# A change to a kernel

A Trainium2 kernel in raw Bass. Each change is traced through the code before it is run; then its result is given, and at the end why.

## The inputs

From the reference program:

~~~python
kernel_name = 'mk_early_fusion_d2_tok_img512_r4_c8302d'
~~~

The reference program's inputs, by name, type and shape:

~~~text
x: float32 [32, 3, 224, 224]
txt: float32 [32, 128, 128]
L0_tok_w: float32 [128, 768]
L0_tok_b: float32 [128]
L0_attn_W_q: float32 [128, 128]
L0_attn_W_k: float32 [128, 128]
L0_attn_W_v: float32 [128, 128]
L0_attn_W_o: float32 [128, 128]
L0_attn_ln_gamma: float32 [128]
L0_attn_ln_beta: float32 [128]
L0_ffn_gate_w: float32 [64, 128]
L0_ffn_w1: float32 [64, 128, 128]
L0_ffn_w3: float32 [64, 128, 128]
L0_ffn_w2: float32 [64, 128, 128]
L0_ffn_sw1: float32 [128, 352]
L0_ffn_sw3: float32 [128, 352]
L0_ffn_sw2: float32 [352, 128]
L1_attn_expand: float32 [128, 544]
L1_attn_project: float32 [256, 128]
L1_attn_position_bias_mult: float32 []
L1_ffn_gate_w: float32 [8, 128]
L1_ffn_w1: float32 [8, 512, 128]
L1_ffn_w2: float32 [8, 128, 512]
L1_ffn_w3: float32 [8, 512, 128]
L1_ffn_sw1: float32 [512, 128]
L1_ffn_sw2: float32 [128, 512]
~~~

## The kernel

This version passes the check below. Parts that the changes do not touch are left out, as marked.

~~~python
from contextlib import ExitStack
import numpy as np
import concourse.bass as bass
from concourse import mybir
F32 = mybir.dt.float32
BF16 = mybir.dt.bfloat16
I32 = mybir.dt.int32
U32 = mybir.dt.uint32
ALU = mybir.AluOpType
ACT = mybir.ActivationFunctionType
AX = mybir.AxisListType
D = 128
B = 32
TOK = 324
TT = 3
R = TOK // TT
NP = 196
KC = 6
NH = 8
HD = 16
# ... lines 21 to 25 left out
SK = NB * HD
NEG = -1.0e30
def wait(eng, sem, value):
    if isinstance(value, int) and value <= 0:
        return
    eng.wait_ge(sem, value)
# ... lines 32 to 58 left out
class Phase:
    def __init__(self, nc, name):
        self.nc, self.name, self.ctx, self.sems = nc, name, ExitStack(), []
    def sb(self, name, shape, dt=F32):
        return self.ctx.enter_context(self.nc.sbuf_tensor(f"{self.name}_{name}", shape, dt))
    def ps(self, name, shape, dt=F32):
        return self.ctx.enter_context(self.nc.psum_tensor(f"{self.name}_{name}", shape, dt))
# ... lines 66 to 80 left out
def constants(nc, g):
    with Phase(nc, "const") as ph:
        s_set = ph.sem("set")
        with nc.Block() as block:
            @block.gpsimd
            def _(pool):
                pool.memset(g.minus_half[:], -0.5).then_inc(s_set, 1)
                pool.memset(g.ident[:], 0.0).then_inc(s_set, 1)
                pool.wait_ge(s_set, 2)
                pool.affine_select(out=g.ident[:], in_=g.ident[:], compare_op=ALU.not_equal, fill=1.0, base=0,
                                   pattern=[[-1, 128]], channel_multiplier=1).then_inc(s_set, 1)
                pool.wait_ge(s_set, 3)
                pool.tensor_copy(g.ident16[:], g.ident[:]).then_inc(s_set, 1)
def embed(nc, g, d):
    U = 4
    with Phase(nc, "emb") as ph:
# ... lines 97 to 107 left out
        part = [[ph.sb(f"{n}part{j}", [D, 3, TOK], BF16) for j in range(U)] for n in "qk"]
        rest = [[ph.sb(f"{n}rest{j}", [D, TOK]) for j in range(U)] for n in "qk"]
        vone = [ph.sb(f"v_{j}", [R, TT, NH, 2 * HD]) for j in range(U)]
# ... lines 111 to 120 left out
        s_turned, s_xnT = ph.sem("turned"), ph.sem("xnT_written")
# ... lines 122 to 127 left out
        LOAD, PATCH, LN, PR = 0, 2, 3, 4
        with nc.Block() as block:
# ... lines 130 to 163 left out
            def _(pe):
                pe.wait_ge(s_w, 96)
                def body(m, j):
# ... lines 167 to 187 left out
                    if a:
                        wait(pe, s_xn, 3 * a.i + 3)
                        wait(pe, s_xnT, a.i)
                        for t in range(TT):
                            mm = nc.tensor.transpose(psT[:, t * R:(t + 1) * R], xn[a.j][:, t, :], g.ident[0:R, 0:R])
# ... lines 193 to 195 left out
            def _(dve):
                dve.wait_ge(s_w, 96)
                dve.wait_ge(s_txt, 32)
                def body(m, j):
                    a = lagged(m, j, LN, U)
                    if a:
# ... lines 202 to 204 left out
                        for t in range(TT):
                            nc.vector.tensor_scalar(xn[a.j][:, t, :], g.h[:, bass.ds(a.i * TT + t, 1), :].rearrange("p o e -> p (o e)"),
                                                    mv[a.j][:, t, 0:1], rstd[a.j][:, t:t + 1], ALU.subtract, ALU.mult).then_inc(s_xn, 1)
# ... lines 208 to 232 left out
            def _(act):
                def body(m, j):
                    a = lagged(m, j, PR, U)
                    if a:
# ... lines 237 to 245 left out
                        nc.scalar.copy(vone[a.j][:, :, :, 0:HD],
                                       psV[0:R, 0:TT * D].rearrange("p (t h e) -> p t h e", t=TT, h=NH)).then_inc(s_vone, 1)
# ... lines 248 to 254 left out
            def _(pool):
# ... lines 256 to 265 left out
                def body(m, j):
# ... lines 267 to 278 left out
                    if proj:
                        parts(proj, 1)
                        wait(pool, s_xn, 3 * proj.i + 3)
                        pool.tensor_tensor(tile_of(g.h, proj.i), tile_of(g.h, proj.i), beta[:].unsqueeze(1).broadcast_to([R, TT, D]), ALU.add).then_inc(s_beta, 1)
# ... lines 283 to 286 left out
        self.I = chunks * 128
# ... lines 288 to 298 left out
SPARE = TOK
# ... lines 300 to 326 left out
    for lo in range(which.start, which.stop, 4):
        at = group * FFN0.E + lo
        _, starts = nc.values_load_multi_w_load_instructions(
            g.first[0:1, at:at + 4], engines=[kind],
            min_val=0, max_val=64 * CAP - 128, skip_runtime_bounds_check_because="a count from zero on top of the expert's first row")
        for start in starts:
            eng.dma_start(d["xs0"][group][bass.ds(start, 128), :], g.zero[:]).then_inc(done, 16)
# ... lines 334 to 339 stand in the diff
        k_st = [ph.sb(f"k_stack{j}", [SK + 2, NH, TOK], BF16) for j in range(U)]
        vone = [ph.sb(f"v_{j}", [R, TT, NH, 2 * HD]) for j in range(U)]
        xn = [ph.sb(f"xn{j}", [R, TT * D]) for j in range(U)]
        wo = ph.sb("wo", [D, D])
        gamma = ph.sb("gamma", [R, D])
        gate = ph.sb("gate", [D, E])
        before = ph.sb("before", [R, R], BF16)
        ones = ph.sb("ones", [R, 128], BF16)
        eps = ph.sb("eps", [R, 1])
        negmax = [ph.sb(f"negmax{j}", [R, TT, NH]) for j in range(2)]
        mpart = [ph.sb(f"mpart{j}", [R, TT, 2 * NH], BF16) for j in range(2)]
        mT = [ph.sb(f"mT{j}", [2 * NH, TOK], BF16) for j in range(2)]
        probs = [ph.sb(f"probs{n}", [R, 4, TT, TOK]) for n in range(2)]
        recip = ph.sb("recip", [R, TT, 4])
        mixed = [ph.sb(f"mixed{j}", [128, 2, TOK]) for j in range(2)]
        ctxv = [ph.sb(f"context{j}", [R, TT, D]) for j in range(2)]
# ... lines 356 to 369 left out
        mask = [ph.sb(f"mask{j}", [R, TT, E], BF16) for j in range(2)]
        rank = ph.sb("rank", [R, TT, E])
        posf = ph.sb("posf", [R, TT * K])
        pos = [ph.sb(f"pos{j}", [R, TT * K], I32) for j in range(2)]
        rows = [ph.sb(f"rows{j}", [128, D]) for j in range(V)]
        rpos = [ph.sb(f"rpos{j}", [128, K], I32) for j in range(V)]
        psN = ph.ps("psN", [128, TT, 512])
        psS = ph.ps("psS", [128, TT, 512])
        psO = ph.ps("psO", [128, 512])
        psM = ph.ps("psM", [128, 512])
        psB = psN[:, :, SPARE:SPARE + 128]
        psMax = psM[:, :].bitcast(BF16)[0:2 * NH, 0:TOK]
        psG = psM[0:R, 0:TT * E].rearrange("p (t e) -> p t e", e=E)
        psR = psG
        psC = psM[:, TT * E:TT * E + E]
        s_w, s_set, s_ones = ph.sem("weights_in"), ph.sem("constants_set"), ph.sem("ones_set")
        s_qk, s_vin, s_xn, s_mout, s_min = ([ph.sem(f"{n}{j}") for j in range(U)] for n in ("qk_in", "v_in", "xn_in", "max_out", "max_in"))
        s_scored, s_max, s_scoredT, s_exp, s_mixed = (ph.sem(n) for n in ("scored", "max", "scoredT", "exp", "mixed"))
        s_heads, s_back = ph.sem("heads_copied"), ph.sem("heads_turned")
        s_mp, s_mturn, s_mT = ph.sem("max_parts"), ph.sem("max_turned"), ph.sem("maxT_written")
        s_recip, s_ctx, s_cturn, s_ctxT = (ph.sem(n) for n in ("recip", "context", "context_turned", "contextT"))
        s_out, s_y, s_z, s_zg, s_h = (ph.sem(n) for n in ("projected", "y", "normalised", "scaled", "h_added"))
        s_stats, s_mv, s_ln, s_rstd, s_shift = ([ph.sem(f"{n}{k}") for k in range(2)] for n in ("stats", "mv", "log", "rstd", "shift"))
        s_xr, s_turned, s_xrT, s_gated, s_logits = (ph.sem(n) for n in ("xr_written", "turned", "xrT_written", "gated", "logits"))
        s_top, s_where, s_expert, s_rep, s_mask = (ph.sem(n) for n in ("top", "where", "expert", "replaced", "mask"))
        s_rankps, s_rank, s_count = ph.sem("rank_multiplied"), ph.sem("rank_written"), ph.sem("counts_added")
# ... lines 396 to 402 left out
        TURNS = B + PICK + 1
# ... lines 404 to 407 left out
        with nc.Block() as block:
            @block.sync
            def _(sp):
# ... lines 411 to 413 left out
                for n in range(TURNS):
                    a = of(n, LOAD)
                    if a is not None:
                        wait(sp, s_scoredT, NH * (a - U + 1))
                        for st, parts, src in ((q_st, QPART, d["q_parts"]), (k_st, KPART, d["k_parts"])):
                            for r, part in enumerate(parts):
                                sp.dma_start(st[a % U][r * HD:(r + 1) * HD, :, :], src[a, :, :, part, :].rearrange("h e t -> e h t")).then_inc(s_qk[a % U], 16)
# ... lines 421 to 428 left out
                    a = of(n, MAXT)
                    if a is not None:
                        wait(sp, s_mixed, 2 * (a - U + 1))
                        sp.dma_start(vone[a % U][:], d["vone"][a]).then_inc(s_vin[a % U], 16)
                        wait(sp, s_y, a - U + 1)
                        sp.dma_start(xn[a % U][:], d["xn"][a].rearrange("p t e -> p (t e)")).then_inc(s_xn[a % U], 16)
                        sp.wait_ge(s_mT, a + 1)
# ... lines 436 to 438 left out
                    a = of(n, NORM)
# ... lines 440 to 442 left out
                    a = of(n, PICK)
# ... lines 444 to 446 left out
                    a = of(n, NORM)
# ... lines 448 to 452 left out
                    a = of(n, PICK)
# ... lines 454 to 457 left out
                    for t in range(NG - 1):
                        part = n - (LAST[t] + PICK + 1)
# ... lines 460 to 487 left out
            def _(pe):
# ... lines 489 to 491 left out
                def mix(a, half):
                    pe.wait_ge(s_exp, NH * a + 4 * half + 4)
                    wait(pe, s_heads, 2 * a + half)
                    for c in range(TT):
                        for r in range(4):
                            mm = nc.tensor.matmul(psO[32 * r:32 * r + 32, 0:TOK], vone[a % U][:, c, 4 * half + r, :], probs[half][:, r, c, :],
                                                  start=(c == 0), stop=(c == TT - 1), tile_position=(0, 32 * r))
                    mm.then_inc(s_mixed, 1)
                for n in range(TURNS):
                    score, mx, mixi, out, norm, pick = (of(n, lag) for lag in (SCORE, MAXT, MIX, OUT, NORM, PICK))
                    for k in range(NH):
                        if mixi is not None:
                            if k == 0:
                                pe.wait_ge(s_min[mixi % U], 16 * (mixi // U + 1))
                                pe.wait_ge(s_vin[mixi % U], 16 * (mixi // U + 1))
                            wait(pe, s_exp, NH * mixi + k)
                            for c in range(TT):
                                mm = nc.tensor.matmul(psS[0:R, c, 0:TOK], k_st[mixi % U][:, k, c * R:(c + 1) * R],
                                                      q_st[mixi % U][:, k, :], start=True, stop=True)
                            mm.then_inc(s_scoredT, 1)
                        if mixi is not None and k == 5:
# ... lines 513 to 528 stand in the diff
                                wait(pe, s_max, TT * (NH * score + k - 1) + t + 1)
                                nc.tensor.matmul(psN[0:R, t, 0:TOK], q_st[score % U][0:SK, k, t * R:(t + 1) * R],
                                                 k_st[score % U][0:SK, k, :], start=True, stop=True).then_inc(s_scored, 1)
                        if mx is not None and k == 1:
                            pe.wait_ge(s_mp, 2 * mx + 2)
                            wait(pe, s_logits, min(mx - 3, B))
                            for t in range(TT):
                                mm = nc.tensor.transpose(psMax[:, t * R:(t + 1) * R], mpart[mx % 2][:, t, :], g.ident16[0:R, 0:R])
                            mm.then_inc(s_mturn, 1)
                        if pick is not None and k == 2:
                            pe.wait_ge(s_mask, pick + 1)
                            wait(pe, s_rank, pick)
                            wait(pe, s_mT, min(pick + PICK - MAXT + 1, B))
                            for t in range(TT):
                                for p in range(t):
                                    nc.tensor.matmul(psR[:, t, :], ones[:, 0:R], mask[pick % 2][:, p, :], start=(p == 0), stop=False)
                                nc.tensor.matmul(psR[:, t, :], before[:], mask[pick % 2][:, t, :], start=(t == 0), stop=True)
                            wait(pe, s_count, pick)
                            for t in range(TT):
                                mm = nc.tensor.matmul(psC, ones[:], mask[pick % 2][:, t, :], start=(t == 0), stop=(t == TT - 1))
                            mm.then_inc(s_rankps, 1)
                        if out is not None and k == 4:
                            pe.wait_ge(s_ctx, 2 * out + 2)
                            wait(pe, s_count, out - 1)
                            wait(pe, s_mT, min(out + OUT - MAXT + 1, B))
                            for t in range(TT):
                                mm = nc.tensor.transpose(psM[:, t * R:(t + 1) * R], ctxv[out % 2][:, t, :], g.ident[0:R, 0:R])
                            mm.then_inc(s_cturn, 1)
                        if out is not None and k == 5:
                            pe.wait_ge(s_ctxT, out + 1)
                            for t in range(TT):
                                mm = nc.tensor.matmul(psM[0:R, t * D:(t + 1) * D], ctxT[out % 2][:, t * R:(t + 1) * R], wo[:],
                                                      start=True, stop=True)
                            mm.then_inc(s_out, 1)
                        if norm is not None and k == 6:
                            pe.wait_ge(s_xr, TT * (norm + 1))
                            wait(pe, s_y, min(norm + 2, B))
                            wait(pe, s_count, norm)
                            for t in range(TT):
                                mm = nc.tensor.transpose(psM[:, t * R:(t + 1) * R], xr[norm % 2][:, t, :], g.ident[0:R, 0:R])
                            mm.then_inc(s_turned, 1)
                        if norm is not None and k == 7:
                            pe.wait_ge(s_xrT, norm + 1)
                            wait(pe, s_logits, norm)
# ... lines 573 to 576 left out
            def _(act):
                nc.scalar.preload_act_table_set("natural_log_exp_and_others")
                act.wait_ge(s_set, 5 + NG)
                def heads(a, half):
                    act.wait_ge(s_mixed, 2 * a + half + 1)
                    wait(act, s_back, 2 * (a - 1))
                    nc.scalar.copy(mixed[a % 2][:, half, :], psO[:, 0:TOK]).then_inc(s_heads, 1)
# ... lines 584 to 591 left out
                for n in range(TURNS):
                    mx, mixi, out, norm, pick = (of(n, lag) for lag in (MAXT, MIX, OUT, NORM, PICK))
                    for k in range(NH):
                        if mixi is not None:
                            act.wait_ge(s_scoredT, NH * mixi + k + 1)
# ... lines 597 to 607 left out
                        if mx is not None and k == 1:
                            act.wait_ge(s_mturn, mx + 1)
                            if mx >= 2:
                                act.wait_ge(s_mout[(mx - 2) % U], 16 * ((mx - 2) // U + 1))
                            nc.scalar.copy(mT[mx % 2][:], psMax).then_inc(s_mT, 1)
                        if norm is not None and k == 3:
                            rstd_of(1, norm)
                        if out is not None and k == 4:
                            act.wait_ge(s_cturn, out + 1)
                            wait(act, s_out, out - 1)
                            nc.scalar.copy(ctxT[out % 2][:], psM[:, 0:TOK]).then_inc(s_ctxT, 1)
# ... lines 619 to 627 left out
                        if norm is not None and k == 6:
# ... lines 629 to 631 left out
                            nc.scalar.copy(xrT[norm % 2][:], psM[:, 0:TOK]).then_inc(s_xrT, 1)
                        if out is not None and k == 7:
                            rstd_of(0, out)
                        if norm is not None and k == 7:
# ... lines 636 to 638 left out
                            nc.scalar.copy(logits[norm % 2][:], psG).then_inc(s_logits, 1)
            @block.vector
            def _(dve):
# ... lines 642 to 654 left out
                def shift_of(q, a):
                    dve.wait_ge(s_rstd[q], a + 1)
                    wait(dve, s_z if q == 0 else s_xr, TT * a)
                    nc.vector.scalar_tensor_tensor(shift[q][:], mv[q][:, :, 0], -1.0, rstd[q][:], ALU.mult, ALU.mult).then_inc(s_shift[q], 1)
                for n in range(TURNS):
                    score, mx, out, norm, pick = (of(n, lag) for lag in (SCORE, MAXT, OUT, NORM, PICK))
                    for k in range(NH):
                        if score is not None:
                            if k == 0:
                                wait(dve, s_mp, 2 * (score - 1))
# ... lines 665 to 670 stand in the diff
                            wait(dve, s_mturn, mx - 1)
                            nc.vector.tensor_copy(mp[:, :, 0:NH], nm[:]).then_inc(s_mp, 1)
                            dve.wait_ge(s_mp, 2 * mx + 1)
                            nc.vector.tensor_tensor(mp[:, :, NH:2 * NH], nm[:], mp[:, :, 0:NH], ALU.subtract).then_inc(s_mp, 1)
                        if pick is not None and k == 0:
                            a = pick
                            dve.wait_ge(s_logits, a + 1)
                            wait(dve, s_top_out[a % 2], 16 * (a // 2))
                            for t in range(TT):
                                nc.vector.max(top[a % 2][:, t, 0:K], logits[a % 2][:, t, :]).then_inc(s_top, 1)
                            dve.wait_ge(s_top, TT * (a + 1))
                            for t in range(TT):
                                nc.vector.max_index(where[:, t, :], top[a % 2][:, t, 0:K], logits[a % 2][:, t, :]).then_inc(s_where, 1)
                            wait(dve, s_mask, a)
# ... lines 685 to 687 left out
                            wait(dve, s_rankps, a - 1)
                            nc.vector.tensor_tensor(mask[a % 2][:], rep[:], logits[a % 2][:], ALU.not_equal).then_inc(s_mask, 1)
                            dve.wait_ge(s_where, TT * (a + 1))
                            nc.vector.tensor_copy(top[a % 2][:, :, K:2 * K], where[:]).then_inc(s_expert, 1)
                        if norm is not None and k == 1:
                            dve.wait_ge(s_z, TT * (norm + 1))
                            wait(dve, s_h, norm)
# ... lines 695 to 711 stand in the diff
                        if pick is not None and k == 3:
                            counts = g.counts[:, GROUP_OF[pick], :]
                            dve.wait_ge(s_rankps, pick + 1)
                            wait(dve, s_posf, TT * pick)
                            wait(dve, s_count, pick)
                            nc.vector.tensor_tensor(rank[:], psR, counts[0:R].unsqueeze(1).broadcast_to([R, TT, E]), ALU.add).then_inc(s_rank, 1)
                            dve.wait_ge(s_rank, pick + 1)
                            nc.vector.tensor_tensor(counts, psC, counts, ALU.add).then_inc(s_count, 1)
                            if pick in LAST:
                                t = LAST.index(pick)
                                dve.wait_ge(s_count, pick + 1)
                                nc.vector.tensor_copy(g.first[:, t * E:(t + 1) * E], counts[0:1]).then_inc(s_first, 1)
                        if pick is not None and k == 4:
                            dve.wait_ge(s_rank, pick + 1)
                            nc.vector.tensor_tensor(rank[:], rank[:], mask[pick % 2][:], ALU.mult).then_inc(s_pick, 1)
                        if norm is not None and k == 4:
                            shift_of(1, norm)
                        if pick is not None and k == 5:
                            dve.wait_ge(s_pick, pick + 1)
                            for t in range(TT):
                                nc.vector.max(posf[:, t * K:(t + 1) * K], rank[:, t, :]).then_inc(s_posf, 1)
                        if pick is not None and k == 6:
                            dve.wait_ge(s_posf, TT * (pick + 1))
                            wait(dve, s_pos_out[pick % 2], 16 * (pick // 2))
                            nc.vector.tensor_copy(pos[pick % 2][:], posf[:]).then_inc(s_pos, 1)
                        if out is not None and k == 5:
# ... lines 738 to 740 left out
                            nc.vector.tensor_tensor(y[out % 2][:].rearrange("p t e -> p (t e)"), psM[0:R, 0:TT * D], xn[out % U][:], ALU.add).then_inc(s_y, 1)
                            dve.wait_ge(s_y, out + 1)
# ... lines 743 to 763 left out
def route(nc, g, d, f, r):
    U = 4
    STAT, NORM, GATE, RANK = 0, 1, 2, 3
    E = f.E
    with Phase(nc, f"route{f.layer}") as ph:
        gate = ph.sb("gate", [D, E])
        before = ph.sb("before", [R, R], BF16)
# ... lines 771 to 789 left out
        s_turned, s_xnT, s_gated, s_logits = (ph.sem(n) for n in ("turned", "xnT_written", "gated", "logits"))
        s_kept, s_first = ph.sem("top_kept"), ph.sem("first_taken")
        s_top, s_where, s_expert, s_rep, s_mask = (ph.sem(n) for n in ("top", "where", "expert", "replaced", "mask"))
        s_rankps, s_rank, s_count = ph.sem("rank_multiplied"), ph.sem("rank_written"), ph.sem("counts_added")
# ... lines 794 to 797 left out
        with nc.Block() as block:
            @block.sync
            def _(sp):
                sp.dma_start(gate[:], d["gate" + str(f.layer)]).then_inc(s_w, 16)
                def body(m, j):
                    a = lagged(m, j, NORM, U)
# ... lines 804 to 834 left out
            def _(pe):
                pe.wait_ge(s_w, 16)
                pe.wait_ge(s_set, 5)
                def body(m, j):
                    a = lagged(m, j, GATE, U)
                    if a:
                        wait(pe, s_xnT, a.i + 1)
                        wait(pe, s_logits, a.i)
# ... lines 843 to 846 left out
                    if a:
                        wait(pe, s_mask, a.i + 1)
                        wait(pe, s_rank, a.i)
                        wait(pe, s_count, a.i)
# ... lines 851 to 853 left out
                    a = lagged(m, j, NORM, U)
                    if a:
                        wait(pe, s_xn, 3 * a.i + 3)
                        wait(pe, s_xnT, a.i)
                        for t in range(TT):
                            mm = nc.tensor.transpose(psT[:, t * R:(t + 1) * R], xn[a.j][:, t, :], g.ident[0:R, 0:R])
# ... lines 860 to 862 left out
            def _(act):
                def body(m, j):
                    a = lagged(m, j, GATE, U)
                    if a:
                        wait(act, s_gated, a.i + 1)
                        wait(act, s_rep if f.K > 1 else s_where, 3 * (a.i - 1))
                        nc.scalar.copy(logits[a.j][:].rearrange("p t e -> p (t e)"), psG[0:R, 0:TT * E]).then_inc(s_logits, 1)
                    a = lagged(m, j, NORM, U)
# ... lines 871 to 879 left out
            def _(dve):
# ... lines 881 to 883 left out
                def body(m, j):
                    a = lagged(m, j, NORM, U)
                    if a:
# ... lines 887 to 889 left out
                        for t in range(TT):
                            nc.vector.tensor_scalar(xn[a.j][:, t, :], tile1(g.h, a.i, t), mv[a.j][:, t, 0:1], rstd[a.j][:, t:t + 1],
                                                    ALU.subtract, ALU.mult).then_inc(s_xn, 1)
# ... lines 893 to 905 left out
                    if a:
                        wait(dve, s_logits, a.i + 1)
# ... lines 908 to 928 left out
                        else:
                            wait(dve, s_expert, a.i + 1)
                            nc.vector.tensor_tensor(mask[a.j][:], r.iota[:].unsqueeze(1).broadcast_to([R, TT, E]),
                                                    tile_of(r.expert, a.i)[:, :, 0:1].broadcast_to([R, TT, E]), ALU.is_equal).then_inc(s_mask, 1)
                    a = lagged(m, j, RANK, U)
                    if a:
                        wait(dve, s_rankps, a.i + 1)
                        wait(dve, s_count, a.i)
# ... lines 937 to 939 left out
                        nc.vector.tensor_tensor(r.counts[:], psC[:, 0:TT * E].rearrange("p (t e) -> p t e", t=TT), r.counts[:], ALU.add).then_inc(s_count, 1)
# ... lines 941 to 947 left out
                nc.vector.tensor_tensor(top_all, top_all, total[:].unsqueeze(2).broadcast_to([R, NTILE, f.K]), ALU.subtract).then_inc(s_soft, 1)
# ... lines 949 to 951 left out
                nc.vector.reciprocal(total[:], total[:]).then_inc(s_soft, 1)
                dve.wait_ge(s_soft, 3)
                nc.vector.tensor_tensor(top_all, top_all, total[:].unsqueeze(2).broadcast_to([R, NTILE, f.K]), ALU.mult).then_inc(s_soft, 1)
def lists(nc, g, d, f, r):
# ... lines 956 to 958 left out
    with Phase(nc, f"lists{f.layer}") as ph:
# ... lines 960 to 967 left out
        with nc.Block() as block:
# ... lines 969 to 973 left out
            def _(dve):
# ... lines 975 to 992 left out
                step(nc.vector.tensor_scalar(r.counts[:], nblk[:], 128.0, None, ALU.mult))
# ... lines 994 to 1001 left out
            def _(sp):
                sp.wait_ge(s_step, 9 + E.bit_length() - 1 + 2 * TT * chunks + 2)
                for t in range(TT):
                    for c in range(chunks):
                        n = min(128, f.blocks - 128 * c)
                        sp.dma_start(d["owner"][t * f.blocks + 128 * c:t * f.blocks + 128 * c + n].unsqueeze(1),
                                     owner_i[0:n, t, c:c + 1]).then_inc(s_out, 16)
                sp.wait_ge(s_out, 16 * TT * chunks)
                sp.dma_start(r.expert_row[:], d["owner"][0:TT * f.blocks].unsqueeze(0)).then_inc(s_in, 16)
                sp.wait_ge(s_in, 16)
def scatter(nc, g, d, f, r):
# ... lines 1013 to 1020 left out
    with Phase(nc, f"scat{f.layer}") as ph:
# ... lines 1022 to 1031 left out
        psB = [ph.ps(f"psB{n}", [128, 512]) for n in range(2)]
# ... lines 1033 to 1040 left out
        with nc.Block() as block:
# ... lines 1042 to 1080 left out
            def _(pe):
                pe.wait_ge(s_w, 16 * (NC + per))
                def body(m, j):
# ... lines 1084 to 1093 left out
                    if a:
                        wait(pe, s_xnT[a.j], 16 * (a.m + 1))
                        lo = 0
                        for c, w in enumerate(f.shared):
# ... lines 1098 to 1100 left out
                            if f.gated:
                                mm = nc.tensor.matmul(psB[n][0:w, 0:TOK], w_in[:, 1, lo:lo + w], xnT[a.j][:], start=True, stop=True)
# ... lines 1103 to 1121 left out
            def _(dve):
                def body(m, j):
                    a = lagged(m, j, HID, U)
                    if a and f.gated:
                        for c, w in enumerate(f.shared):
                            n = (a.j * NC + c) % 2
                            wait(dve, s_act, NC * a.i + c + 1)
                            nc.vector.tensor_tensor(hid[a.j % HS][0:w, c, :], hid[a.j % HS][0:w, c, :], psB[n][0:w, 0:TOK], ALU.mult).then_inc(s_hid, 1)
                    a = lagged(m, j, PLACE, U)
                    if a:
# ... lines 1132 to 1136 left out
                        for t in range(TT):
                            nc.vector.tensor_tensor(hot4[:, t], r.iota[:].unsqueeze(1).broadcast_to([R, K, E]),
                                                    chosen[:, t].unsqueeze(2).broadcast_to([R, K, E]), ALU.is_equal).then_inc(s_hot, 1)
                        wait(dve, s_hot, 3 * a.i + 3)
                        wait(dve, s_row, a.i + 1)
                        nc.vector.tensor_tensor(hot4, hot4, rank.unsqueeze(2).broadcast_to([R, TT, K, E]), ALU.mult).then_inc(s_pick, 1)
# ... lines 1143 to 1153 left out
def experts(nc, g, d, f, r):
    U = 4
    LOAD, TURN, UP, BACK, DOWN = 0, 2, 3, 4, 5
    xs, ys = d["xs" + str(f.layer)], d["ys" + str(f.layer)]
    I, C, G = f.I, f.C, f.G
# ... lines 1159 to 1162 left out
    with Phase(nc, f"exp{f.layer}") as ph:
# ... lines 1164 to 1176 left out
        s_xturn, s_xT, s_up, s_silu, s_hid, s_hturn, s_hT, s_down, s_y = (ph.sem(n) for n in (
# ... lines 1178 to 1180 left out
        else:
            h1, h3 = ([p[:, k, :].unsqueeze(1) for p in psH] for k in range(2))
# ... lines 1183 to 1190 left out
        with nc.Block() as block:
# ... lines 1192 to 1203 left out
            def _(pe):
# ... lines 1205 to 1210 left out
                def body(t, base, m, j):
                    a = lagged(m, j, TURN, U, N)
                    if a:
# ... lines 1214 to 1216 left out
                        for b in range(G):
                            mm = nc.tensor.transpose(psX[n][:, b * 128:(b + 1) * 128], x[a.j][:, b, :], g.ident[:])
# ... lines 1219 to 1233 left out
                    a = lagged(m, j, BACK, U, N)
                    if a:
# ... lines 1236 to 1238 left out
                        for c in range(G * C):
                            mm = nc.tensor.transpose(psT[:, c * 128:(c + 1) * 128], hid[n][:, c * 128:(c + 1) * 128], g.ident[:])
                        mm.then_inc(s_hturn, 1)
                    a = lagged(m, j, DOWN, U, N)
                    if a:
# ... lines 1244 to 1246 left out
                        wait(pe, s_y, base + a.i)
# ... lines 1248 to 1254 left out
            def _(act):
                def body(t, base, m, j):
# ... lines 1257 to 1267 left out
                    if a:
                        wait(act, s_y, base + a.i + 1)
# ... lines 1270 to 1273 left out
            def _(dve):
                def body(t, base, m, j):
                    a = lagged(m, j, UP, U, N)
                    if a:
                        n = a.j % 2
                        wait(dve, s_silu, base + a.i + 1)
                        nc.vector.tensor_tensor(by_block(hid[n]), by_block(hid[n]), h3[n], ALU.mult).then_inc(s_hid, 1)
                    a = lagged(m, j, BACK, U, N)
# ... lines 1282 to 1287 left out
                    if a:
                        wait(dve, s_down, base + a.i + 1)
                        wait(dve, s_y_out[a.j], 16 * (a.m + t * visits[a.j]))
                        nc.vector.tensor_copy(y[a.j][:].rearrange("p b e -> p (b e)"), psY[:, 0:G * D]).then_inc(s_y, 1)
# ... lines 1292 to 1308 left out
class Rows:
# ... lines 1310 to 1314 left out
    def fetch(self, nc, pool, g, d, r, a, t, ks=None):
        f, n = self.f, (t - self.first) * B + a.i
        ks = ks or range(f.K)
        half = max(f.K // 2, 1)
        freed = f.K * (n - self.slots)
        for k in ks:
            if k % half == 0:
                wait(pool, self.s_add, freed + k + half)
# ... lines 1323 to 1329 left out
    def add(self, nc, dve, g, r, a, t, k, count):
# ... lines 1331 to 1336 left out
        for kk in range(k, k + count):
            if kk > 0:
                wait(dve, self.s_add, f.K * n + kk)
            nc.vector.scalar_tensor_tensor(hh, self.got[a.j][:, kk, :], r.top[:, at, kk:kk + 1].rearrange("p o e -> p (o e)"), hh,
                                           ALU.mult, ALU.add).then_inc(self.s_add, 1)
# ... lines 1342 to 1364 left out
def lists0(nc, g, d, r):
# ... lines 1366 to 1368 left out
    with Phase(nc, "lists0") as ph:
# ... lines 1370 to 1383 left out
        with nc.Block() as block:
# ... lines 1385 to 1390 left out
            def _(dve):
# ... lines 1392 to 1411 left out
                step(nc.vector.tensor_scalar(r.start[:], nblk[:], 128.0, -1.0, ALU.mult, ALU.add))
                for group in range(NG):
                    for c in range(CH):
                        step(nc.vector.tensor_scalar(below[:, group, c, :], last[:, group, :], block_no[:, c:c + 1], None, ALU.is_le))
                    step(nc.vector.tensor_tensor(upto[:, group], below[:, group], last[:, group, :].unsqueeze(1).broadcast_to([128, CH, E]), ALU.mult))
                step(nc.vector.tensor_reduce(owner[:], below[:], AX.X, ALU.add))
                step(nc.vector.tensor_reduce(begin[:], upto[:], AX.X, ALU.max))
                step(nc.vector.tensor_tensor(inside[:], block_no[:].unsqueeze(1).broadcast_to([128, NG, CH]), begin[:], ALU.subtract))
                step(nc.vector.tensor_scalar(inside[:], inside[:], 128.0, 1.0, ALU.mult, ALU.add))
# ... lines 1421 to 1440 left out
            def _(sp):
# ... lines 1442 to 1447 left out
                sp.dma_start(r.list[:].rearrange("o (k n) -> o k n", n=LISTN), d["blocks0"].rearrange("k g b -> (k g) b")[:, 0:LISTN].unsqueeze(0)).then_inc(s_in, 16)
# ... lines 1449 to 1458 left out
def experts0(nc, g, d, r):
    U = 4
    S = 3
    LOAD, TURN, UP, BACK, DOWN = 0, 2, 3, 4, 5
    I, G = FFN0.I, 4
# ... lines 1464 to 1474 left out
    PER = 6
    with Phase(nc, "exp0") as ph:
# ... lines 1477 to 1489 left out
        pick = ph.sb("pick", [128, PER, K, K])
# ... lines 1491 to 1501 left out
        s_xturn, s_xT, s_up, s_silu, s_hid, s_hturn, s_hT, s_down, s_y, s_add = (ph.sem(n) for n in (
# ... lines 1503 to 1553 left out
        with nc.Block() as block:
# ... lines 1555 to 1575 left out
            def _(pe):
                for n in range(NT + DOWN):
# ... lines 1578 to 1608 left out
                    if a is not None:
                        at = [e * FFN0.W for e in entries(0, a, mybir.EngineType.PE)]
                        pe.wait_ge(s_hT, a + 1)
                        wait(pe, s_y, a)
# ... lines 1613 to 1636 left out
            def _(act):
                padded = list(range(0, E, 4))
                for n in range(NT + DOWN):
# ... lines 1640 to 1650 left out
                    if a is not None:
# ... lines 1652 to 1654 left out
                        nc.scalar.copy(y[a % 2][:].rearrange("p b e -> p (b e)"), psY[:, 0:G * D]).then_inc(s_y, 1)
# ... lines 1656 to 1661 left out
                    if a is not None:
                        act.wait_ge(s_y, a + 1)
# ... lines 1664 to 1685 left out
            def _(dve):
                for j in range(2):
                    nc.vector.memset(xfT[j][:], 0.0).then_inc(s_zero, 1)
                def place(tile, part):
                    i = tile.n - GROUP_TILES[tile.group][0].n
                    if part == 0:
                        wait(dve, s_posf, tile.n)
                        dve.wait_ge(s_split, 3 * tile.group + 3)
                        nc.vector.tensor_tensor(hot[:], r.iota[:].unsqueeze(1).broadcast_to([128, K, E]),
                                                expert[:, i, :].unsqueeze(2).broadcast_to([128, K, E]), ALU.is_equal).then_inc(s_hot, 1)
                    elif part == 1:
                        dve.wait_ge(s_hot, tile.n + 1)
                        nc.vector.tensor_tensor(hot[:], hot[:], r.start[:, tile.group, :].unsqueeze(1).broadcast_to([128, K, E]),
                                                ALU.mult).then_inc(s_pick, 1)
# ... lines 1700 to 1716 left out
                def softmax(t, part):
# ... lines 1718 to 1725 left out
                    else:
# ... lines 1727 to 1729 left out
                        nc.vector.reciprocal(sums, sums).then_inc(s_soft, 1)
                        dve.wait_ge(s_soft, base + 4)
                        nc.vector.tensor_tensor(tops, tops, wide, ALU.mult).then_inc(s_soft, 1)
                def order_gates(t, c, part):
# ... lines 1734 to 1736 left out
                    if part == 0:
                        dve.wait_ge(s_split, 3 * t + 3)
                        wait(dve, s_gate, n)
                        nc.vector.tensor_tensor(pick[:, 0:count], both[:, :, K:2 * K].unsqueeze(2).broadcast_to([128, count, K, K]),
                                                expert[:, lo:lo + count, :].unsqueeze(3).broadcast_to([128, count, K, K]), ALU.is_equal).then_inc(s_same, 1)
                    elif part == 1:
                        dve.wait_ge(s_same, n + 1)
                        dve.wait_ge(s_soft, 5 * t + 5)
                        nc.vector.tensor_tensor(pick[:, 0:count], pick[:, 0:count], both[:, :, 0:K].unsqueeze(2).broadcast_to([128, count, K, K]),
                                                ALU.mult).then_inc(s_weigh, 1)
                    else:
                        dve.wait_ge(s_weigh, n + 1)
                        nc.vector.tensor_reduce(both[:, :, K:2 * K], pick[:, 0:count], AX.X, ALU.add).then_inc(s_gate, 1)
                for n in range(NT + DOWN):
                    a = at_turn(n, UP)
                    if a is not None:
                        dve.wait_ge(s_silu, a + 1)
                        nc.vector.tensor_tensor(by_block(hid[a % 2]), by_block(hid[a % 2]), h3[a % 2], ALU.mult).then_inc(s_hid, 1)
# ... lines 1755 to 1760 left out
                    if part is not None and part < NC:
                        c, wd = part, SH[part]
                        dve.wait_ge(s_sact, NC * pair + c + 1)
                        nc.vector.tensor_tensor(act_sh[0:wd, c, :], act_sh[0:wd, c, :], psA[0:wd, W2:2 * W2], ALU.mult).then_inc(s_shid, 1)
# ... lines 1765 to 1772 left out
                    if a is not None:
# ... lines 1774 to 1785 left out
                        for tile, part in adds_in(a):
# ... lines 1787 to 1791 left out
                            for k in range(part * K // 2, (part + 1) * K // 2):
# ... lines 1793 to 1795 left out
                                nc.vector.scalar_tensor_tensor(hh, got[u % S][0:tile.rows, k, :], r.top[0:tile.rows, tile.n, k:k + 1], hh,
                                                               ALU.mult, ALU.add).then_inc(s_add, 1)
# ... lines 1798 to 1822 left out
def mix0(nc, g, d, r):
    S = 4
    SUM, NORM, UP = 1, 2, 3
# ... lines 1826 to 1833 left out
    with Phase(nc, "mix") as ph:
# ... lines 1835 to 1856 left out
        s_hx, s_turned, s_nxT, s_qk, s_qkT = (ph.sem(n) for n in ("hx", "turned", "nxT_written", "qk_multiplied", "qkT_written"))
# ... lines 1858 to 1870 left out
        with nc.Block() as block:
# ... lines 1872 to 1968 left out
            def _(dve):
                for n in range(TURNS):
                    a = pair(n, NORM)
                    if a is not None:
# ... lines 1973 to 1975 left out
                        for t in range(2):
                            nc.vector.tensor_scalar(nx[a % 2][:, t, :], r.h[:, 2 * a + t, :], mv[a % 2][:, t, 0:1], second[:, t:t + 1],
                                                    ALU.subtract, ALU.mult).then_inc(s_nx, 1)
# ... lines 1979 to 2014 left out
        r.both = own.sb("gates", [128, NFT, 2 * FFN0.K])
# ... lines 2016 to 2031 left out
def attention1(nc, g, d):
    U = 2
    LOAD, SCORE, TURN, MIX, CAT, OUT = 0, 1, 2, 3, 4, 5
    PAIRS = [(t, c) for t in range(TT) for c in range(t + 1)]
    with Phase(nc, "at1") as ph:
        proj = ph.sb("project", [128, NCAT, D])
        mult = ph.sb("bias_mult", [R, 1])
# ... lines 2039 to 2046 left out
        recip = [ph.sb(f"recip{j}", [R, TT]) for j in range(U)]
# ... lines 2048 to 2060 left out
        s_scored, s_sc, s_max, s_exp, s_recip = (ph.sem(n) for n in ("scored", "biased", "max", "exp", "recip"))
        s_pturn, s_pT, s_mixed, s_attn, s_cturn, s_catT, s_out, s_add, s_h = (ph.sem(n) for n in (
# ... lines 2063 to 2200 left out
def program(nc, d, upto=99):
    ctx = ExitStack()
    with ctx:
        g = Shared()
        g.ident = ctx.enter_context(nc.sbuf_tensor("ident", [128, 128], F32))
# ... lines 2206 to 2291 left out
~~~

## The check

Each version is built for the chip and then run in the instruction-level simulator with its race detector on. The run must end, and the outputs must be finite and agree with the reference within bounds. A version can fail by a data race, a semaphore race, a deadlock, NaN or inf, wrong values, a read of memory that it has not written, or a refusal by the build. The simulator fills memory that was never written with NaN and refuses most reads of bytes that still belong to an earlier tile.

## Change 1, to the kernel above

~~~diff
--- before.py
+++ after.py
@@ -334,6 +334,7 @@
 def front(nc, g, d):
     U, V = 4, 8
     LOAD, SCORE, MAXT, MIX, OUT, NORM, PICK, SEND = range(8)
+    BACK = (0, 3)
     E, K = FFN0.E, FFN0.K
     with Phase(nc, "front") as ph:
         q_st = [ph.sb(f"q_stack{j}", [SK + 2, NH, TOK], BF16) for j in range(U)]
@@ -513,16 +514,15 @@
                             mix(mixi, 0)
                         if out is not None and k == 1:
                             mix(out, 1)
-                        if out is not None and 2 <= k <= 3:
-                            pe.wait_ge(s_heads, 2 * out + k - 1)
-                            wait(pe, s_ctx, 2 * out + k - 2)
+                        if out is not None and k in BACK:
+                            half = BACK.index(k)
+                            pe.wait_ge(s_heads, 2 * out + half + 1)
+                            wait(pe, s_ctx, 2 * out + half)
                             wait(pe, s_max, TT * (NH * score + k) if score is not None else TT * NH * B)
                             for t in range(TT):
-                                mm = nc.tensor.transpose(psB[0:R, t, :], mixed[out % 2][:, k - 2, t * R:(t + 1) * R], g.ident[:])
+                                mm = nc.tensor.transpose(psB[0:R, t, :], mixed[out % 2][:, half, t * R:(t + 1) * R], g.ident[:])
                             mm.then_inc(s_back, 1)
                         if score is not None:
-                            if k == 4 and out is not None:
-                                pe.wait_ge(s_ctx, 2 * out + 2)
                             if k == 0:
                                 pe.wait_ge(s_qk[score % U], 16 * NDMA * (score // U + 1))
                             for t in range(TT):
@@ -665,6 +665,18 @@
                             for t in range(TT):
                                 dve.wait_ge(s_scored, TT * (NH * score + k) + t + 1)
                                 nc.vector.tensor_reduce(negmax[score % 2][:, t, k:k + 1], psN[0:R, t, 0:TOK], AX.X, ALU.max, negate=True).then_inc(s_max, 1)
+                        if out is not None and k in BACK:
+                            part = BACK.index(k)
+                            half = 2 * out + part
+                            turned = psB[0:R].rearrange("p t (h e) -> p t h e", e=2 * HD)
+                            dve.wait_ge(s_back, half + 1)
+                            wait(dve, s_ctx, half)
+                            nc.vector.reciprocal(recip[:], turned[:, :, :, HD]).then_inc(s_recip, 1)
+                            dve.wait_ge(s_recip, half + 1)
+                            wait(dve, s_cturn, out - 1)
+                            nc.vector.tensor_tensor(ctxv[out % 2][:, :, part * 64:(part + 1) * 64].rearrange("p t (h e) -> p t h e", e=HD),
+                                                    turned[:, :, :, 0:HD], recip[:].unsqueeze(3).broadcast_to([R, TT, 4, HD]),
+                                                    ALU.mult).then_inc(s_ctx, 1)
                         if mx is not None and k == 0:
                             mp, nm = mpart[mx % 2], negmax[mx % 2]
                             dve.wait_ge(s_max, TT * NH * (mx + 1))
@@ -695,17 +707,6 @@
                             nc.vector.tensor_tensor(z[:], z[:], gamma[:].unsqueeze(1).broadcast_to([R, TT, D]), ALU.mult).then_inc(s_zg, 1)
                             dve.wait_ge(s_zg, norm + 1)
                             nc.vector.tensor_tensor(tile_of(g.h, norm), tile_of(g.h, norm), z[:], ALU.add).then_inc(s_h, 1)
-                        if out is not None and 2 <= k <= 3:
-                            half = 2 * out + k - 2
-                            turned = psB[0:R].rearrange("p t (h e) -> p t h e", e=2 * HD)
-                            dve.wait_ge(s_back, half + 1)
-                            wait(dve, s_ctx, half)
-                            nc.vector.reciprocal(recip[:], turned[:, :, :, HD]).then_inc(s_recip, 1)
-                            dve.wait_ge(s_recip, half + 1)
-                            wait(dve, s_cturn, out - 1)
-                            nc.vector.tensor_tensor(ctxv[out % 2][:, :, (k - 2) * 64:(k - 1) * 64].rearrange("p t (h e) -> p t h e", e=HD),
-                                                    turned[:, :, :, 0:HD], recip[:].unsqueeze(3).broadcast_to([R, TT, 4, HD]),
-                                                    ALU.mult).then_inc(s_ctx, 1)
                         if norm is not None and k == 2:
                             dve.wait_ge(s_h, norm + 1)
                             statistics(1, norm, lambda t: g.h[:, norm * TT + t, :])
~~~

### Trace

1. Hunks in order.
 - `BACK = (0, 3)` in `front`: the slots k at which the two halves are turned.
 - PE: the `psB` transposes move from k = 2, 3 to k = 0, 3. `half` replaces `k - 2` in the `mixed` index and in the waits on `s_heads` and `s_ctx`. The `k == 4` wait `s_ctx >= 2 * out + 2` ahead of the score matmuls is removed.
 - DVE, added: the block of `reciprocal` and `tensor_tensor` from `psB` into `recip` and `ctxv` now stands right after the score reductions, at k in BACK. It touches `s_back`, `s_recip`, `s_cturn` and `s_ctx`.
 - DVE, removed: the old block at k = 2, 3, after the norm work.

2. Indices. `BACK.index(0)` = 0 and `BACK.index(3)` = 1. For out = 0, PE waits for `s_heads` 1 then 2, and `s_ctx` 0 then 1. DVE waits for `s_back` 1 then 2, and writes `ctxv` columns 0:64 then 64:128. For out = 31 the `s_ctx` waits are 62 and 63, and DVE uses half = 62 and 63. The later wait `pe.wait_ge(s_ctx, 2 * out + 2)` before the `ctxv` transposes at k = 4 still finds both halves. The counts agree.

3. Memory of `psB`. `psN` is `[128, TT, 512]` in F32, so each t is one 2 KiB bank. The scores use columns 0:324 and `psB` uses 324:452 of the same bank. The bytes are disjoint and 452 is below 512. R = 108 partitions touch all four quadrants. Each transpose and each score matmul (`start=True, stop=True`) completes its own output, so cleared written-bits do not damage finished data in the other columns.

4. Does half 0 have its input at k = 0? `mix(mixi, 0)` runs at k = 5 of the previous turn, when this `out` was `mixi`, so its issue precedes the new wait. The ACT call of `heads(a, 0)` is in left-out lines. If it stood at ACT k = 1 of the out turn, ACT would first need `s_scoredT` for k = 1 while PE stood at k = 0, and that would be a cycle. At any slot up to k = 0 of the out turn there is none. The printed lines do not decide this, so no deadlock is claimed. Half 1 stays at k = 3, after `mix(out, 1)` at k = 1.

5. Cycle between PE and DVE at k = 0. Take turn n = 4: score = 3, mixi = 1, out = 0. PE transposes after `s_max >= 3 * (8 * 3 + 0) = 72`, the reductions of the previous turn. It then issues the three score matmuls for k = 0, each behind `s_max` 70, 71, 72. DVE reduces them, reaching `s_max` 75, and waits for `s_back` 1, whose producer was issued earlier on PE. Its `wait(dve, s_cturn, out - 1)` is void here; for out = 16 it asks for 15, given at k = 4 of the previous turn. This closes.

6. Reuse of `recip` and `ctxv`. `wait(dve, s_ctx, half)` ensures that the previous multiply has read `recip`. `dve.wait_ge(s_recip, half + 1)` orders the reciprocal before the multiply, which the Trainium skill's Vector engine page requires even on one engine. `ctxv[out % 2]` was last read by the transposes of out - 2, covered by `s_cturn >= out - 1`. Each DVE instruction takes only one tensor from PSUM, `turned`; `recip` is in SBUF. The operands are legal.

7. Which PE writes can meet the new DVE reads of `psB`? The first are the transposes of half 1 at k = 3: `wait(pe, s_ctx, 2 * out + half)` asks for 2 * out + 1, so they come after the half-0 read. This pair closes, but score matmuls into the same banks run at k = 1 and k = 2 before it.

8. Trace k = 1 at n = 4. PE runs the scoredT matmuls into `psS` behind `s_exp`, then `mix(0, 1)` into `psO` behind `s_exp` 8 and `s_heads` 1. k = 1 is not in BACK, so the `s_ctx` wait is skipped. The score matmul for t waits `TT * (NH * score + k - 1) + t + 1`, which is 73, 74, 75, and writes `psN[0:R, t, 0:TOK]`. Those values come from the k = 0 reductions alone.

9. DVE increments `s_max` to 75 at the last k = 0 reduction, and only afterwards runs `nc.vector.reciprocal(recip[:], turned[:, :, :, HD])` and the multiply, both reading all three banks of `psN`. Is there another path from `s_ctx` 1 to PE before the k = 1 score matmuls? The visible waits are `s_exp`, `s_heads` and `s_max`. The `heads` function waits on `s_mixed` and on `s_back`, the latter signalling the transpose and not the read. The `s_mp` wait at k = 1 stands after the score matmuls in PE order. No printed edge orders the DVE reads against those writes.

10. Does that matter with disjoint columns? The Trainium skill's PSUM page says that a TensorE write and a VectorE read in one bank and quadrant at once collide, whatever columns they touch, and must be guarded by bank and quadrant. The matmul for t = 2 is released by exactly the reduction after which DVE starts the reciprocal, so overlap is likely whenever PE is already waiting there.

11. The earlier placement had this covered. After half 0 at k = 2, PE at k = 3 waited for `s_ctx` 2 * out + 1 before further scores. After half 1, the `k == 4` wait held the scores until 2 * out + 2. With half 0 at k = 0 nothing stands at k = 1.

12. The same hole appears at k = 4. DVE reads half 1 after the k = 3 reductions (`s_max` 84 in turn 4), and PE at k = 4 waits only for `s_max` 82, 83, 84. The removed line was the guard. The remaining `s_ctx` wait at k = 4 stands before the `psM` transposes, after the score matmuls. The hole recurs in every turn that has both `score` and `out`, from n = 4 to n = 32.

13. At n = 33 to 35 score is None, `s_max` is 768 and no score matmul follows, so only the `psB` traffic remains and it is ordered.

14. Weighing. Indices, `recip`, `ctxv` and the half-1 transposes are ordered. The unordered pair is the PE score write at k = 1 against the DVE `psB` read of half 0 in the same three banks, first met at n = 4, with its twin at k = 4. It is missing on every schedule. The values would probably survive, since the bytes are disjoint, so the forecast is a PSUM bank conflict rather than wrong values. A deadlock through the unseen `heads` slot is only a residual possibility.

Verdict before the run: it fails with a data race (chance of passing: 8 in 100).

### Result

The version failed with a data race.

~~~text
PsumBankConflict: PSUM bank conflict (core 0): PE WRITE(front_psN) and the earlier DVE READ(front_psN) both use PSUM bank 0, partitions 0-31, and nothing orders them: the earlier instruction is DVE instruction #500 and engine PE is only synchronized with DVE instructions through #497.
Prior Instruction I-14305 : DVE Reciprocal wait:S[front_heads_turned]>=1 out=[dt.float32@front_recip_set:[[12, 108], [1, 12]]] in=[dt.float32@front_psN_set+340:[[1536, 108], [512, 3], [32, 4]]]  update:S[front_recip]++1
Current Instruction I-7212 :  PE Matmult wait:S[front_max]>=73 out=[dt.float32@front_psN_set:[[1536, 108], [1, 324]]] in=[dt.bfloat16@front_k_stack3_set+324:[[2592, 96], [1, 324]], dt.bfloat16@front_q_stack3_set+324:[[2592, 96], [1, 108]]] start_tensor_calc=True stop_tensor_calc=True tile_size=(128, 128) tile_position=(0, 0)  update:S[front_scored]++1
~~~

## Trying a fix

Steps 8 to 12 found it: the PE Matmult on `front_max` >= 73 is the k = 1, t = 0 score write, and DVE #500 is the half-0 reciprocal, while PE knows DVE only through #497. A repair needs `s_ctx` awaited before scores at k = 1 and, for step 12's twin, k = 4.

~~~diff
--- before.py
+++ after.py
@@ -526,4 +526,6 @@
                             if k == 0:
                                 pe.wait_ge(s_qk[score % U], 16 * NDMA * (score // U + 1))
+                            if out is not None and k - 1 in BACK:
+                                pe.wait_ge(s_ctx, 2 * out + BACK.index(k - 1) + 1)
                             for t in range(TT):
                                 wait(pe, s_max, TT * (NH * score + k - 1) + t + 1)
~~~

PE now waits for 2 * out + 1 at k = 1 and 2 * out + 2 at k = 4, so both `psB` reads end before the next scores. DVE reaches each increment straight after that slot's reductions, whose scores and transposes PE has already issued; no cycle is visible. The reported reciprocal shows that the first `s_heads` wait was met. A left-out line that depends on the old slots remains the smaller risk. Chance of passing: 92 in 100.

The patched version passed the check.

The pass confirms that the two `s_ctx` waits close the reported pair and stop no engine for good; neither wait was tested alone, and the patched version was not run on a chip. The patch cures the fault: both reads end before the next score matmuls, and `BACK = (0, 3)` stays. It gives up the overlap of those reads with the scores of k = 1 and k = 4.

## Why change 1 failed

The deciding rule is in the message and on the Trainium skill's PSUM page: order accesses by bank and quadrant, not by bytes. The page gives `PSUM_COLLISION`, wrong data for colliding reads and status 1004, so a run on a chip could raise that error and return wrong values whenever the two overlap (not run). Before the change, the k = 3 transposes' `s_ctx` wait and the removed `k == 4` wait protected the scores.

The trace in hindsight. The forecast was right. Steps 8 and 9 decided it, and both hold.

False:
- Step 5, "it asks for 15, given at k = 4 of the previous turn": out = 14 raises `s_cturn` to 15, two turns earlier.
- Step 7, "The first are the transposes of half 1": the k = 1 score matmuls come first, as its own last sentence says.
- Step 14, "The values would probably survive": the PSUM page says colliding reads mostly return wrong data, at disjoint columns too.

Step 4 rested on the left-out `heads` calls. The reported `reciprocal`, waiting on `front_heads_turned` >= 1, shows that no deadlock stopped the run before the conflict, and the patched version, which keeps both slots, ran to its end. Step 12's twin at k = 4 is real by the code, but no run reported it; the patched version guards it.

To carry over. When a PSUM read is moved to another slot or its wait removed, check every later access by another engine to the same bank and quadrant, disjoint columns included, for a path of waits that starts at the completion of that read, directly or through other engines. An increment by an earlier instruction of the reading engine does not cover the read.
